# A change to a kernel

A Trainium2 kernel in raw Bass. Each change is traced through the code before it is run; then its result is given, and at the end why.

## The inputs

The reference program's inputs, by name, type and shape:

~~~text
x: float32 [4, 512, 128]
ctx_1024: float32 [4, 77, 128]
itok_BxS_0_1023: int32 [4, 512]
itok_BxS2_0_2047: int32 [4, 77]
mask_Bx1xSxS2_if1: int32 [4, 1, 512, 77]
L0_xattn_W_out: float32 [128, 128]
L0_xattn_b_out: float32 [128]
L0_ffn_W1: float32 [8, 128, 512]
L0_ffn_b1: float32 [8, 512]
L0_ffn_W2: float32 [8, 512, 128]
L0_ffn_b2: float32 [8, 128]
L0_ffn_Wr: float32 [128, 8]
L0_ffn_br: float32 [8]
L1_xattn_W_q: float32 [128, 128]
L1_xattn_b_q: float32 [128]
L1_xattn_W_k: float32 [128, 128]
L1_xattn_b_k: float32 [128]
L1_xattn_W_v: float32 [128, 128]
L1_xattn_b_v: float32 [128]
L1_ffn_router_w: float32 [128, 8]
L1_ffn_router_b: float32 [8]
L1_ffn_sw1: float32 [128, 256]
L1_ffn_sb1: float32 [256]
L1_ffn_sw2: float32 [256, 128]
L1_ffn_sb2: float32 [128]
L1_ffn_rw1: float32 [8, 128, 256]
L1_ffn_rb1: float32 [8, 256]
L1_ffn_rw2: float32 [8, 256, 128]
L1_ffn_rb2: float32 [8, 128]
L2_xattn_q1_w: float32 [128, 128]
L2_xattn_q2_w: float32 [128, 128]
L2_xattn_kv1_w: float32 [256, 128]
L2_xattn_kv2_w: float32 [256, 128]
L2_xattn_proj_w: float32 [128, 128]
L2_xattn_proj_b: float32 [128]
L2_xattn_norm_w: float32 [128]
L2_xattn_lambda_1: float32 [1, 16, 1, 1]
L2_xattn_lambda_2: float32 [1, 16, 1, 1]
L2_ffn_Wg: float32 [128, 8]
L2_ffn_bg: float32 [8]
L2_ffn_W1: float32 [8, 128, 512]
L2_ffn_b1: float32 [8, 512]
L2_ffn_W2: float32 [8, 512, 128]
L2_ffn_b2: float32 [8, 128]
L3_xattn_Wqkv: float32 [384, 128]
L3_xattn_Wout: float32 [128, 128]
L3_xattn_b_out: float32 [128]
L3_xattn_Wgate: float32 [128, 128]
L3_xattn_b_gate: float32 [128]
L3_xattn_gamma: float32 [128]
L3_xattn_beta: float32 [128]
L3_ffn_rms_weight: float32 [128]
L3_ffn_gate_w: float32 [8, 128]
L3_ffn_w1: float32 [8, 448, 128]
L3_ffn_w2: float32 [8, 128, 448]
L3_ffn_w3: float32 [8, 448, 128]
~~~

## The kernel

This version passes the check below. Parts that the changes do not touch are left out, as marked.

~~~python
from contextlib import ExitStack
import numpy as np
import concourse.bass as bass
from concourse import mybir
F32 = mybir.dt.float32
F32R = mybir.dt.float32r
I32 = mybir.dt.int32
U32 = mybir.dt.uint32
ALU = mybir.AluOpType
ACT = mybir.ActivationFunctionType
AX = mybir.AxisListType
P = 128
B, S, K, D = 4, 512, 77, 128
NT = B * S // P
TG = S // P
# ... lines 16 to 18 left out
E = 8
# ... lines 20 to 35 left out
NVB = -(-NBLK // VB)
WIDE = [103, 103, HR * K - 206]
WIDE_AT = [0, 103, 206]
# ... lines 39 to 45 stand in the diff
SPARE_TILES = TILES - 2 * B * S // SLOTS
SORTED = E * REGION + SPARE_TILES * SLOTS
PARAMS = [
    ("ident", 128), ("heads", HR), ("hmask", NBLK * TW), ("wrap", K + P), ("ctxT", B * K), ("ctx", B * D), ("L0x_wo", D), ("L0x_bias", D), ("ones", P),
# ... lines 50 to 74 left out
def build(nc, x_in, par_in, mask_in, w_in, out, sorted_rows_of, sorted_y, q_dram, keys_dram):
# ... lines 76 to 89 left out
    class Signal:
        def __init__(self, role, total):
            sm, base = roles.get(role) or (ctx.enter_context(nc.semaphore(role)), 0)
            self.sem, self.base, self.total = sm, base, total
            roles[role] = (sm, base + total)
        def at(self, n):
            return self.base + n
    def sem(name, total=1):
        return Signal(name, total)
    with ctx:
        X = sb("X", [P, NT, D])
# ... lines 101 to 187 left out
        earlier_sum = sb("earlier_sum", [P, 2, NT + 1, E])
        scales = sb("scales", [P, 2, NT])
# ... lines 190 to 193 left out
        PS = ctx.enter_context(nc.psum_tensor("PS", [P, 8, 512], F32))
        def pc(name, rows=P):
            at, n = COLUMN[name]
            return par[0:rows, at:at + n]
# ... lines 198 to 203 left out
        emptied = {f: plain_sem(f"{f}_rows_emptied") for f in ("L2f", "L3f")}
        stored = plain_sem("stored")
        v_step = plain_sem("vector_step")
# ... lines 207 to 263 left out
        def kv_stage(tag):
# ... lines 265 to 267 left out
            total = first_vb + (NVB if multi else 0) + (tag == "L3x")
# ... lines 269 to 415 left out
            def part(step, **engines):
# ... lines 417 to 432 left out
                v.wait_ge(kv_first["upper"].sem, kv_first["upper"].at(g + 1))
# ... lines 434 to 439 left out
        def norm_stage(tag, x_ready, twice=False, post=None, before=None):
# ... lines 441 to 446 left out
            upper = x_up if tag in ("L0f", "L1f", "L0x") else None
# ... lines 448 to 579 left out
        def proj_stage(tag, xT_ready, ff):
# ... lines 581 to 634 left out
            def lower(v, g):
                c = slice(g * 512, g * 512 + 512)
                v.wait_ge(q_up.sem, q_up.at(g + 1))
                nc.vector.tensor_tensor(x_low[:, c], qb[:, c], x_up[:, c].bitcast(F32), ALU.subtract)\
                    .then_inc(q_ready.sem, 1)
# ... lines 640 to 649 left out
        def key_stage(tag, sets, kv):
# ... lines 651 to 658 left out
            def pool_key_halves(p, st):
# ... lines 660 to 674 left out
            def pool_spread(p, part):
# ... lines 676 to 678 left out
            def pool_keys(p, st):
# ... lines 680 to 683 left out
        def wide_stage(tag, q_ready, kv, nm, lead, frees, route):
# ... lines 685 to 689 left out
            ky = key_stage(tag, sets, kv)
# ... lines 691 to 720 left out
            x_done = sem("x_done", NT)
# ... lines 722 to 771 left out
            def sync(sp):
# ... lines 773 to 800 left out
                def ones(n):
# ... lines 802 to 831 left out
            def tensor(pe):
# ... lines 833 to 850 left out
                def turn(i):
                    pe.wait_ge(rows_ready.sem, rows_ready.at(i + 1))
                    for j in range(TG):
                        last = nc.tensor.transpose(PS[:, bank_of(("turn", i)), j * P:j * P + P], max_rows[:, j, :, :].rearrange("p g c -> p (g c)"), ident)
                    last.then_inc(turn_psum.sem, 1)
                def products(n, h):
# ... lines 857 to 1049 left out
                    nc.scalar.activation(shiftT[:, :], PS[:, bank_of(("turn", i)), :], ACT.Copy).then_inc(shift_ready.sem, 1)
# ... lines 1051 to 1094 left out
            return dict(tensor=tensor, vector=vector, scalar=scalar, pool=pool, pool_early=pool_early, sync=sync, x_done=x_done,
                        products=(prod_ready, 2 * steps))
        def attention_stage(tag, q_ready, q_per, kv, after_nm, route=None, plain_ready=None, own=None):
            kb = kb_of[tag]
            sets = 1
            units = NT
            scale = {"L0x": float(D) ** -0.5, "L3x": 1.0}[tag]
            ky = key_stage(tag, sets, kv)
            kb_ready = ky["ready"]
            scores_ready = sem("scores", units)
# ... lines 1105 to 1118 left out
            x_done = sem("x_done", NT)
            if tag == "L3x":
                g_tanh = sem("gate_tanh", NT)
                diff_ready = sem("attended_less_xn", NT)
                residual = sem("residual", NT)
# ... lines 1124 to 1219 left out
                    nc.tensor.matmul(y, pc("ones"), pc(f"{tag}_bias"), start=True, stop=False)
# ... lines 1221 to 1275 left out
            def vector(v, st):
                def maxima(u, between=None):
                    t = tile_of(u)
                    v.wait_ge(scores_ready.sem, scores_ready.at(u + 1))
# ... lines 1280 to 1309 left out
                def finish(t):
                    v.wait_ge(y_psum.sem, y_psum.at(t + 1))
                    y = PS[:, 7, P:2 * P]
                    if tag == "L3x":
                        v.wait_ge(g_tanh.sem, g_tanh.at(t + 1))
                        nc.vector.tensor_tensor(gdiff[:, t % 2, :], y, xn[:, t, :], ALU.subtract).then_inc(diff_ready.sem, 1)
                    else:
                        nc.vector.tensor_tensor(X[:, t, :], y, X[:, t, :], ALU.add).then_inc(x_done.sem, 1)
                def gate_out(t):
# ... lines 1319 to 1322 left out
                    v.wait_ge(residual.sem, residual.at(t + 1))
                    nc.vector.scalar_tensor_tensor(X[:, t, :], d, 0.5, X[:, t, :], ALU.mult, ALU.add)\
                        .then_inc(x_done.sem, 1)
# ... lines 1326 to 1403 left out
            def pool(p, st):
# ... lines 1405 to 1409 left out
                for t in range(NT):
                    shift(t)
                    if tag == "L3x":
                        p.wait_ge(plain_ready.sem, plain_ready.at(t + 1))
                        nc.gpsimd.tensor_tensor(X[:, t, :], X[:, t, :], xn[:, t, :], ALU.add).then_inc(residual.sem, 1)
# ... lines 1415 to 1421 left out
                    if t in next_lower_at:
                        after_nm["lower"](p, next_lower_at[t])
                    if route:
# ... lines 1425 to 1431 stand in the diff
            exp_ready = sem("exp", B)
            pT_psum = sem("pT_psum", B)
            pT_ready = sem("pT", B)
            o_psum = sem("o_psum", B)
            x_done = sem("x_done", NT)
            def tensor(pe):
                def scores(b):
# ... lines 1439 to 1445 left out
                    last.then_inc(scores_ready.sem, 1)
# ... lines 1447 to 1451 left out
                for b in range(B):
# ... lines 1453 to 1468 left out
                    if b >= 2:
                        pe.wait_ge(x_done.sem, x_done.at(TG * (b - 1)))
# ... lines 1471 to 1476 left out
            def vector(v, st):
                def shift(b):
                    v.wait_ge(scores_ready.sem, scores_ready.at(b + 1))
# ... lines 1480 to 1483 left out
                    nc.vector.tensor_tensor(score[:, b % 2, 0:TG, :], ps, m.unsqueeze(2).to_broadcast([P, TG, K]),
                                            ALU.subtract).then_inc(shifted.sem, 1)
                shift(0)
                for b in range(B):
# ... lines 1488 to 1496 left out
                    for j in range(TG):
                        t = TG * b + j
                        nc.vector.scalar_tensor_tensor(X[:, t, :], PS[:, 4 + b % 2, j * P:j * P + P], r[:, j:j + 1],
                                                       X[:, t, :], ALU.mult, ALU.add).then_inc(x_done.sem, 1)
# ... lines 1501 to 1533 left out
        def route_stage(tag, xT_ready):
# ... lines 1535 to 1538 left out
            wT_psum = sem("wT_psum", 0 if tag == "L3f" else NG)
            wT_ready = sem("wT", 0 if tag == "L3f" else NG)
            b2_psum = sem("b2_psum", 0 if tag == "L3f" else NG)
# ... lines 1542 to 1562 left out
                        nc.tensor.matmul(PS[:, 7, i * P:i * P + P], pc("before"), oh, start=True, stop=True)
                        last = nc.tensor.matmul(PS[:, 7, (2 + i) * P:(3 + i) * P], pc("ones"), oh, start=True, stop=True)
# ... lines 1565 to 1598 left out
            def vector(v, st, middle):
# ... lines 1600 to 1615 left out
                nc.vector.tensor_tensor(pr, lg, over_e(m1), ALU.subtract).then_inc(e_in.sem, 1)
# ... lines 1617 to 1642 left out
                else:
# ... lines 1644 to 1675 left out
                    if tag == "L2f":
                        v.wait_ge(count_psum.sem, count_psum.at(1))
                        before = PS[:, 7, 0:2 * P].rearrange("p (t e) -> p t e", e=E)
# ... lines 1679 to 1690 left out
                        nc.vector.tensor_tensor(work, pos, before, ALU.add).then_inc(v_step, st.one())
# ... lines 1692 to 1729 left out
        def sparse_route(tag, x_ready):
            groups = [(0, 4), (4, 8), (8, 12), (12, 16)]
            parts = {"L2f": groups, "L3f": [(0, 8), (8, 12), (12, 16)]}[tag]
            late = len(groups) - 1
            full = FULL[tag]
            late_banks = {"L2f": (6, 7, 6, 7), "L3f": (0, 1, 2, 3)}[tag]
            last_part = len(parts) - 1
            step_of = {
# ... lines 1738 to 1744 stand in the diff
            def groups_before(t):
                return sum(t1 <= t for _, t1 in groups)
# ... lines 1747 to 1755 left out
            ranks_psum = sem("ranks", len(parts))
# ... lines 1757 to 1760 left out
            totals_psum = sem("totals", 1)
            tiles_ready = sem("tile_places", 1)
            gap_ready = sem("gate_gap", 1)
            exp_ready = sem("gate_exp", 1)
            gates_ready = sem("gates", 1)
            full_psum = sem("full_totals", 1 if full else 0)
            full_ready = sem("full_tile_places", 1 if full else 0)
            full_scattered = sem("full_rows_scattered", 16 * 2 * EARLY if full else 0)
            scattered = sem("rows_scattered", 16 * 2 * (NT - EARLY if full else NT))
            ranks_bank = {}
            def logits_group(u):
                return due("logits", u)
            def ranks_part(u):
                return due("ranks", u)
# ... lines 1775 to 1787 left out
            def tensor_ranks(pe, part, bank):
# ... lines 1789 to 1791 left out
                pe.wait_ge(oh_ready.sem, oh_ready.at(part + 1))
                place = PS[:, bank, 0:2 * n]
                nc.tensor.matmul(place, pc("before"), onehots[:, :, t0:t1, :], start=True, stop=False)
                nc.tensor.matmul(place, pc("ones"), earlier_sum[:, :, t0:t1, :], start=False, stop=False)
                nc.tensor.matmul(place[:, 0:n], pc("ones"), earlier_sum[:, 1, t0:t1, :], start=False, stop=False)
                last = nc.tensor.matmul(place[:, n:2 * n], pc("ones"), earlier_sum[:, 0, t0 + 1:t1 + 1, :], start=False, stop=True)
                if tag == "L2f":
                    within = PS[:, bank, 2 * n:4 * n]
                    nc.tensor.matmul(within, pc("before"), onehots[:, :, t0:t1, :], start=True, stop=False)
# ... lines 1801 to 1807 stand in the diff
                rows_copied(a, g)
            def rows_turned(a, g, bank):
                a.wait_ge(rows_psum.sem, rows_psum.at(g + 1))
                scale = pc("L3f_rms") if tag == "L3f" else 1.0
# ... lines 1812 to 1832 left out
            def apply(v, st, g):
                v.wait_ge(rstd_ready.sem, rstd_ready.at(g + 1))
                for t in range(*groups[g]):
                    nc.vector.tensor_scalar(rows[:, 0, t, 0:D], X[:, t, :], mv[:, t, 0:1], rstd[:, 1 if tag == "L3f" else 0, t:t + 1],
                                            ALU.subtract, ALU.mult).then_inc(rows_ready.sem, 1)
# ... lines 1838 to 1866 left out
            def choose(v, st, part):
# ... lines 1868 to 1870 left out
            def choose_second(v, st, part):
# ... lines 1872 to 1877 left out
                if part == 0:
                    nc.vector.memset(earlier_sum[:, :, 0, :], 0.0).then_inc(v_step, st.one())
                    if t1 == 2 * TG:
                        oh = onehots[:, :, 0:t1, :].rearrange("p a (h j) e -> p a h j e", h=2)
                        total = earlier_sum[:, :, 1:t1 + 1, :].rearrange("p a (h j) e -> p a h j e", h=2)
                        nc.vector.tensor_copy(total[:, :, :, 0, :], oh[:, :, :, 0, :]).then_inc(v_step, st.one())
# ... lines 1884 to 1900 left out
            def place(v, st, part, bank):
# ... lines 1902 to 1905 left out
                v.wait_ge(ranks_psum.sem, ranks_psum.at(part + 1))
# ... lines 1907 to 1913 left out
                v.wait_ge(ranks_read.sem, ranks_read.at(part + 1))
# ... lines 1915 to 1968 left out
            def pool_scatter(p, part, which):
                t0, t1 = parts[part]
                n = t1 - t0
                p.wait_ge(emptied[tag], 16 * (E + 1))
                p.wait_ge(ids_ready.sem, ids_ready.at(1))
                p.wait_ge(second_ready.sem, second_ready.at(groups_before(t1)))
                p.wait_ge(places_ready.sem, places_ready.at(part + 1))
                for k in which:
                    i, t = k // n, t0 + k % n
                    nc.gpsimd.indirect_dma_start(sorted_x, bass.IndirectOffsetOnAxis(ap=row_at[:, i * NT + t:i * NT + t + 1], axis=0),
                                                 rows[:, i, t, :], None).then_inc((full_scattered if full and t < EARLY else scattered).sem, 16)
# ... lines 1980 to 1993 left out
                nc.tensor.matmul(PS[:, late_banks[3], 0:2 * E], pc("ones"), earlier_sum[:, :, NT, :], start=True, stop=True)\
# ... lines 1995 to 2001 left out
            def late_choose(v, st):
                read_logits(v, st, late, late_banks[1])
                choose(v, st, last_part)
                choose_second(v, st, last_part)
                nc.vector.tensor_tensor(gate[:, 2, :], top[:, 1, :], top[:, 0, :], ALU.subtract).then_inc(gap_ready.sem, 1)
# ... lines 2007 to 2012 stand in the diff
                tile_table(v, st)
                gates(v, st)
# ... lines 2015 to 2021 left out
            def tile_list(v, st, start, gap, first, n, ready, out):
# ... lines 2023 to 2033 left out
                if first is None:
                    nc.vector.scalar_tensor_tensor(place_of, pc("tile_number")[:, 0:n], float(SLOTS), place_of, ALU.mult, ALU.add).then_inc(v_step, st.one())
                else:
                    nc.vector.tensor_tensor(place_of, first, place_of, ALU.add).then_inc(v_step, st.one())
                v.wait_ge(v_step, st.n)
                nc.vector.tensor_copy(out, tile_sums[:, :, 0:n]).then_inc(ready.sem, 1)
# ... lines 2040 to 2046 stand in the diff
                nc.vector.scalar_tensor_tensor(n_rows, total[:, 1, :], -float(SLOTS), counts[:, 4, 0:E], ALU.add, ALU.add).then_inc(v_step, st.one())
                v.wait_ge(v_step, st.n)
                pairs = compared[:, 0:E * E].rearrange("p (e k) -> p e k", e=E)
                nc.vector.tensor_tensor(pairs, n_rows.unsqueeze(2).to_broadcast([P, E, E]),
                                        pc("thresholds").rearrange("p (e k) -> p e k", e=E), ALU.is_ge).then_inc(v_step, st.one())
                v.wait_ge(v_step, st.n)
                nc.vector.tensor_reduce(n_full, pairs, AX.X, ALU.add).then_inc(v_step, st.one())
                v.wait_ge(v_step, st.n)
                nc.vector.tensor_scalar(gap, n_full, -float(SLOTS), float(REGION), ALU.mult, ALU.add).then_inc(v_step, st.one())
                sums_over_experts(v, st, n_full, start)
                tile_list(v, st, start, gap, None, full, full_ready, full_at[:, :, :])
                nc.vector.tensor_scalar(start, start, float(full), None, ALU.min).then_inc(v_step, st.one())
                nc.vector.memset(taken[:, E:E + 1], 0.0).then_inc(v_step, st.one())
                v.wait_ge(v_step, st.n)
                nc.vector.tensor_tensor(taken[:, 0:E], start[:, 1:E + 1], start[:, 0:E], ALU.subtract).then_inc(v_step, st.one())
                v.wait_ge(v_step, st.n)
                nc.vector.tensor_scalar(region_gap[:, :], taken[:, 1:E + 1], float(SLOTS), float(REGION), ALU.mult, ALU.add).then_inc(v_step, st.one())
                nc.vector.tensor_scalar(tile_from[:, :], pc("tile_number"), taken[:, 0:1], float(SLOTS), ALU.add, ALU.mult).then_inc(v_step, st.one())
                v.wait_ge(v_step, st.n)
            def tile_table(v, st):
                v.wait_ge(totals_psum.sem, totals_psum.at(1))
                total = PS[:, late_banks[3], 0:2 * E].rearrange("p (a e) -> p a e", a=2)
                n_rows, n_tiles, gap, start = counts[:, 0, 0:E], counts[:, 1, 0:E], counts[:, 2, 0:E], counts[:, 3, :]
                nc.vector.tensor_copy(counts[:, 4, 0:E], total[:, 0, :]).then_inc(v_step, st.one())
                v.wait_ge(v_step, st.n)
                nc.vector.tensor_tensor(n_rows, counts[:, 4, 0:E], total[:, 1, :], ALU.add).then_inc(v_step, st.one())
# ... lines 2073 to 2079 left out
                if full:
                    nc.vector.scalar_tensor_tensor(gap, n_tiles, -float(SLOTS), region_gap[:, :], ALU.mult, ALU.add).then_inc(v_step, st.one())
                    nc.vector.tensor_tensor(n_rows, n_tiles, taken[:, 0:E], ALU.subtract).then_inc(v_step, st.one())
# ... lines 2083 to 2085 left out
                else:
                    nc.vector.tensor_scalar(gap, n_tiles, -float(SLOTS), float(REGION), ALU.mult, ALU.add).then_inc(v_step, st.one())
                    sums_over_experts(v, st, n_tiles, start)
                    tile_list(v, st, start, gap, None, TILES, tiles_ready, tile_at[:, :, :])
            def gates(v, st):
# ... lines 2091 to 2109 left out
                nc.vector.tensor_tensor(w2, ratio, work, ALU.mult).then_inc(v_step, st.one())
                v.wait_ge(v_step, st.n)
                nc.vector.tensor_tensor(w1, work, rank_in[:, 0, :], ALU.mult).then_inc(v_step, st.one())
# ... lines 2113 to 2121 stand in the diff
                        ranks_read=ranks_read, tensor_rows=tensor_rows, tensor_logits=tensor_logits, tensor_ranks=tensor_ranks,
                        scalar_rows=scalar_rows, vector_start=vector_start, vector_between=vector_between, vector_middle=vector_middle, vector_step=vector_step, vector_step_first=vector_step_first, vector_inside=vector_inside, due=due, pool_power=pool_power, pool_scatter=pool_scatter,
                        pool_tile=pool_tile, pool_tail=pool_tail, late=dict(tensor=late_tensor, scalar=late_scalar, vector=late_vector, pool=late_pool),
# ... lines 2125 to 2127 left out
                        late_choose=late_choose, late_place=late_place, tile_table=tile_table, gates=gates,
                        late_power=lambda p: pool_power(p, late), late_scatter=late_scatter,
                        full_ready=full_ready, full_scattered=full_scattered,
                        tiles_ready=tiles_ready, gates_ready=gates_ready, scattered=scattered)
        def sparse_stage(tag, ro, kv=None, after_nm=None, keys=None, before=None):
            kv_parts = kv["parts"] if kv else {}
            def kv_part(engine, step, *args):
                f = kv_parts.get(engine, {}).get(step)
# ... lines 2136 to 2141 stand in the diff
            mats = 2 if gated else 1
            halves = (halves_3 if gated else halves_2)[:, :].rearrange("p (b m u h) -> p b m u h", b=2, m=mats, u=2)
            sorted_x = sorted_rows_of[tag]
            x_slots, y_slots, pack_slots, y_back = tile_rows[tag], tile_out[tag], packs[tag], returned[tag]
            y_bank, x_bank = (6, 7) if gated else (4, 3)
            h_banks = (0, 1, 2) if gated else (0, 1, 2, 5)
# ... lines 2148 to 2155 left out
            xT_psum = sem("tile_xT_psum", TILES)
            xT_up = sem("tile_xT_upper", TILES)
            xT_low = sem("tile_xT_lower", TILES)
            w_up_ready = sem("tile_w_upper", TILES)
            w_low = [sem(f"tile_w_lower{m}", TILES) for m in range(mats)]
            h_psum = sem("tile_h_psum", TILES * chunks)
            s_ready = sem("tile_silu", TILES * chunks if gated else 0)
            h_ready = sem("tile_h_gated" if gated else "tile_h", TILES * chunks)
            y_psum = sem("tile_y_psum", TILES)
            y_ready = sem("tile_y_biased" if not gated else "tile_y", TILES)
            residual = sem("moe_residual", NT if gated else 0)
            x_done = sem("moe_x_done", NT)
# ... lines 2168 to 2170 left out
            def second(i):
# ... lines 2172 to 2177 left out
            def sync(sp):
# ... lines 2179 to 2195 left out
                if full:
# ... lines 2197 to 2204 left out
                    sp.wait_ge(ro["full_scattered"].sem, ro["full_scattered"].at(16 * 2 * EARLY))
# ... lines 2206 to 2212 left out
                    sp.wait_ge(ro["scattered"].sem, ro["scattered"].at(16 * 2 * (NT - EARLY)))
# ... lines 2214 to 2217 left out
                else:
# ... lines 2219 to 2222 left out
                    sp.wait_ge(ro["scattered"].sem, ro["scattered"].at(16 * 2 * NT))
# ... lines 2224 to 2242 left out
            def tensor(pe):
                def turn(i):
                    pe.wait_ge(x_slot_loaded[i % 8].sem, x_slot_loaded[i % 8].at(16 * (i // 8 + 1)))
                    if i:
                        pe.wait_ge(xT_low.sem, xT_low.at(i))
                    for j in range(2):
                        last = nc.tensor.transpose(PS[:, x_bank, j * P:j * P + P], x_slots[:, i % 8, j, 0:D], ident)
                    last.then_inc(xT_psum.sem, 1)
                def hidden(i):
                    for m in range(mats):
                        pe.wait_ge(w_low[m].sem, w_low[m].at(i + 1))
                    pe.wait_ge(xT_low.sem, xT_low.at(i + 1))
                    up, low = (xT_slots[:, i % 2, u, :] for u in range(2))
                    for k in range(chunks):
                        n = i * chunks + k
                        if n >= n_banks:
                            pe.wait_ge(h_ready.sem, h_ready.at(n - n_banks + 1))
                        for m in range(mats):
                            w_up, w_low_half = (halves[:, i % 2, m, u, k * rows:(k + 1) * rows] for u in range(2))
                            dst = PS[0:rows, 3 * m + h_banks[n % n_banks], 0:SLOTS]
                            nc.tensor.matmul(dst, w_up, up, start=True, stop=False)
                            nc.tensor.matmul(dst, w_up, low, start=False, stop=False)
                            last = nc.tensor.matmul(dst, w_low_half, up, start=False, stop=True)
                        last.then_inc(h_psum.sem, 1)
                def output(i):
# ... lines 2268 to 2270 left out
                    w2 = second(i)
                    for j in range(2):
                        for k in range(chunks):
# ... lines 2274 to 2288 stand in the diff
                        turn(i + 2)
                    if i + 1 < TILES and i + 1 != full:
                        hidden(i + 1)
                    output(i)
                    if i == full - 1:
                        turn(full)
                        turn(full + 1)
                        hidden(full)
                    kv_part("tensor", i, pe)
            def scalar(a, st):
                def upper(i):
                    a.wait_ge(xT_psum.sem, xT_psum.at(i + 1))
                    if i >= 2:
                        a.wait_ge(h_psum.sem, h_psum.at(chunks * (i - 1)))
                    scale = pc("L3f_rms") if gated else 1.0
                    nc.scalar.activation(xT_slots[:, i % 2, 0, :], PS[:, x_bank, 0:SLOTS], ACT.Copy, scale=scale)\
                        .then_inc(xT_up.sem, 1)
                def upper_weights(i):
                    a.wait_ge(pack_loaded[i % 4].sem, pack_loaded[i % 4].at(16 * (i // 4 + 1)))
                    if i >= 2:
                        a.wait_ge(h_psum.sem, h_psum.at(chunks * (i - 1)))
                    for m, w in enumerate(firsts(i)):
                        nc.scalar.activation(halves[:, i % 2, m, 0, :], w, ACT.Copy)\
                            .then_inc(*((w_up_ready.sem, 1) if m == mats - 1 else (a_step, st.one())))
                def activate(i):
                    for k in range(chunks):
                        n = i * chunks + k
                        a.wait_ge(h_psum.sem, h_psum.at(n + 1))
                        if gated:
                            if n >= 3:
                                a.wait_ge(h_ready.sem, h_ready.at(n - 2))
                            nc.scalar.activation(gact[0:rows, n % 3, :], PS[0:rows, n % 3, 0:SLOTS], act).then_inc(s_ready.sem, 1)
                            continue
                        if k == 0 and i >= 2:
                            a.wait_ge(y_psum.sem, y_psum.at(i - 1))
                        nc.scalar.activation(hT[0:rows, i % 2, k, 0:SLOTS], PS[0:rows, h_banks[n % n_banks], 0:SLOTS], act,
# ... lines 2325 to 2334 stand in the diff
                for i in range(TILES):
                    kv_part("scalar", i, a, st)
                    if i + 2 < TILES:
                        if i + 2 not in (full, full + 1):
                            upper(i + 2)
# ... lines 2340 to 2358 stand in the diff
                    nc.scalar.dma_start(y_back[:, 1, TG * g:TG * g + TG, :], y_rows(1, g)).then_inc(y_back_loaded[g].sem, 16)
                a.wait_ge(ro["gates_ready"].sem, ro["gates_ready"].at(1))
# ... lines 2361 to 2365 left out
            def vector(v, st):
                def lower(i):
                    v.wait_ge(xT_up.sem, xT_up.at(i + 1))
                    up, low = xT_slots[:, i % 2, 0, :].bitcast(F32), xT_slots[:, i % 2, 1, :]
                    if gated:
                        nc.vector.scalar_tensor_tensor(low, PS[:, x_bank, 0:SLOTS], pc("L3f_rms"), up, ALU.mult, ALU.subtract)\
                            .then_inc(xT_low.sem, 1)
                    else:
                        nc.vector.tensor_tensor(low, PS[:, x_bank, 0:SLOTS], up, ALU.subtract).then_inc(xT_low.sem, 1)
                def lower_weights(i):
                    m = mats - 1
                    v.wait_ge(w_up_ready.sem, w_up_ready.at(i + 1))
                    nc.vector.tensor_tensor(halves[:, i % 2, m, 1, :], firsts(i)[m], halves[:, i % 2, m, 0, :].bitcast(F32), ALU.subtract)\
                        .then_inc(w_low[m].sem, 1)
                def multiply(i):
                    for k in range(chunks):
                        n = i * chunks + k
                        v.wait_ge(s_ready.sem, s_ready.at(n + 1))
                        if k == 0 and i >= 2:
# ... lines 2385 to 2406 stand in the diff
                for i in range(TILES):
                    if i + 2 < TILES:
# ... lines 2409 to 2418 stand in the diff
                            v.wait_ge(y_scattered[i % 4].sem, y_scattered[i % 4].at(32 * (i // 4)))
                        nc.vector.tensor_tensor(y_slots[:, i % 4, :, :], PS[:, y_bank, 0:2 * D].rearrange("p (j d) -> p j d", j=2),
                                                biases(i)[1].unsqueeze(1).to_broadcast([P, 2, D]), ALU.add).then_inc(y_ready.sem, 1)
                    if i == full - 1:
                        lower_weights(full)
# ... lines 2424 to 2430 stand in the diff
                    for g in range(NG):
                        combine(v, st, g)
            def combine(v, st, g):
# ... lines 2434 to 2440 left out
                nc.vector.tensor_tensor(X[:, c, :], X[:, c, :], y_back[:, 1, c, :], ALU.add).then_inc(x_done.sem, TG)
            def pool(p, st):
                def lower_weights(i):
                    if gated:
# ... lines 2445 to 2459 stand in the diff
                        nc.gpsimd.indirect_dma_start(sorted_y, bass.IndirectOffsetOnAxis(ap=at, axis=0), y_slots[:, i % 4, j, :], None,
                                                     bounds_check=2 * B * S - 1, oob_is_err=False).then_inc(y_scattered[i % 4].sem, 16)
                    if i == 6 and kv and kv["pool"]:
                        kv["pool"](p, st)
                    if i == 15 and kv:
                        keys["halves"](p, st)
# ... lines 2466 to 2470 left out
        def ffn_stage(tag, nm, ro, kv=None, after_nm=None):
# ... lines 2472 to 2480 left out
            n_e, chunks, rows, gated = c["experts"], c["chunks"], c["rows"], c["gated"]
# ... lines 2482 to 2484 left out
            h_ready = sem("h_gated" if gated else "h", steps * chunks)
            x_split = sem("x_lower", NG)
            w_split = sem("w_halves", n_e)
            upper, halves = split_space(tag)
# ... lines 2489 to 2511 left out
            def tensor(pe):
                if tag == "L0f":
                    pe.wait_ge(par_in_2, 16)
                def hidden(n, ks=range(chunks)):
                    hidden_of(pe, n, ks)
                def output(n):
                    e = n // NG
                    if n % NG == 0:
                        pe.wait_ge(w_loaded[tag][w_third(tag, e)], 48 if gated else 32)
# ... lines 2521 to 2601 left out
            def vector(v, st):
# ... lines 2603 to 2620 left out
                v.wait_ge(ro["w_ready"].sem, ro["w_ready"].at(1))
# ... lines 2622 to 2655 left out
            def lower(p, g):
                p.wait_ge(upper_ready.sem, upper_ready.at(g + 1))
                p.wait_ge(logits_read.sem, logits_read.at(g + 1))
                cols = slice(g * 512, g * 512 + 512)
                nc.gpsimd.tensor_tensor(x_low[:, cols], xnT[:, cols], upper[:, cols].bitcast(F32), ALU.subtract)\
                    .then_inc(x_split.sem, 1)
# ... lines 2662 to 2690 left out
        stages.append(dict(vector=constants_vector, pool=constants_pool))
# ... lines 2692 to 2696 left out
        stages.append(dict(tensor=tensor_start))
        def after(sm, base=0):
# ... lines 2699 to 2707 left out
        for layer in range(4):
            tag = f"L{layer}x"
            next_norm = {}
            if layer == 0:
                kv = kv_stage(tag)
                nm = norm_stage(tag, x_ready)
                kv_first.update(upper=nm["upper_ready"], q_ready=sem("x_lower", NG))
# ... lines 2715 to 2860 left out
            if layer < 2:
                nm = norm_stage(tag, x_ready, before="attention")
                next_norm.update(nm)
                ro = route_stage(tag, nm["ready"])
                if tag == "L0f":
                    add(dict(pool=ro["pool_clear"]))
                ff = ffn_stage(tag, nm, ro, kv, norm_after_ffn)
                next_norm.update(route_tensor=ro["tensor"], lower=ff["lower"], hidden=ff["hidden"], split_weights=ff["split_weights"])
                if tag == "L0f":
                    add(dict(pool=ff["pool_early"]))
                if tag in ("L0f", "L1f",):
                    add(dict(vector=nm["vector"], pool=nm["pool"]))
                else:
# ... lines 2874 to 2880 stand in the diff
            x_ready = after(ff["x_done"], ff["base"])
        block = ctx.enter_context(nc.Block())
        @block.sync
        def _(sp):
            sync_program(sp, ff["x_done"], x_dones, sparse_syncs)
# ... lines 2886 to 2908 left out
def bilinear(n_in, n_out):
# ... lines 2910 to 2912 left out
    at = (np.arange(n_out, dtype=np.float64) + 0.5) * inv - 0.5
    x = np.abs(at[None, :] - np.arange(n_in, dtype=np.float64)[:, None]) / kernel_scale
    w = np.maximum(0.0, 1.0 - x)
    total = w.sum(axis=0, keepdims=True)
# ... lines 2917 to 2919 left out
def tables():
# ... lines 2921 to 2943 left out
    before = np.arange(P)[:, None] < np.arange(P)[None, :]
# ... lines 2945 to 2947 left out
    for i, (at, w) in enumerate(zip(WIDE_AT, WIDE)):
        head_cols[0:w, i] = head_of[at:at + w, None] == np.arange(32)[None, :] // HD
    return dict(minus_head=minus_head, head_cols=head_cols.reshape(P, -1), ident=np.eye(P), heads=heads.reshape(P, RG, HR).sum(axis=1), headsc=heads * float(HD) ** -0.5, hmask=hmask, wrap=wrap, before=before, ones=np.ones((P, P)), cos=cos, sin=sin, tbias=tb,
                iota=np.tile(np.arange(E), (P, 1)), thresholds=np.tile(SLOTS * np.arange(E), (P, E)),
                earlier=np.tile((np.arange(E)[None, :] < np.arange(E + 1)[:, None]).reshape(1, -1), (P, 1)),
                tile_number=np.tile(np.arange(TILES), (P, 1)), region_start=np.tile(REGION * np.arange(E), (P, 1)),
                row_ids=np.arange(2 * NT)[None, :] // NT * NT * P + np.arange(2 * NT)[None, :] % NT + NT * np.arange(P)[:, None])
def rotated_rows(w):
    return np.concatenate([w.reshape(H, 2, HD // 2, D)[:, 1:2], w.reshape(H, 2, HD // 2, D)[:, 0:1]], axis=1).reshape(D, D)
def kernel(**inp):
# ... lines 2958 to 2992 left out
    for name, (at, n) in COLUMN.items():
# ... lines 2994 to 2997 left out
    def second(w, n):
# ... lines 2999 to 3002 left out
        at = 0
# ... lines 3004 to 3028 left out
    sorted_rows_of = {f: nc.dram_tensor(f"{f}_sorted_x", (SORTED, ROW), F32).ap() for f in ("L2f", "L3f")}
# ... lines 3030 to 3037 left out
~~~

## The check

Each version is built for the chip and then run in the instruction-level simulator with its race detector on. The run must end, and the outputs must be finite and agree with the reference within bounds. A version can fail by a data race, a semaphore race, a deadlock, NaN or inf, wrong values, a read of memory that it has not written, or a refusal by the build. The simulator fills memory that was never written with NaN and refuses most reads of bytes that still belong to an earlier tile. The race detector takes semaphore waits and drains, with what follows from them, as order. Queue order serves between TensorE's matmuls and transposes, except in the row-tile case below; on another engine it does not order a compute instruction's write after an earlier compute instruction's read, whatever the distance. It also counts as data races, when nothing orders them, two engines on one PSUM bank and 32-partition quadrant, reads included; two matmuls from different row tiles of one tiling mode into one bank and quadrant; and two Pool instructions in which different Q7 cores both read or both write the same 16 partitions, the cores being counted from each operand's start partition. A wait on an engine's compute instruction covers its earlier compute instructions. Most reads of SBUF or PSUM bytes last written under another tensor's name are refused, padding included.

## Change 1, to the kernel above

~~~diff
--- before.py
+++ after.py
@@ -39,7 +39,7 @@
 SLOTS = 256
 EARLY = NT - TG
 TILES = 2 * B * S // SLOTS + E - 1
-FULL = {"L2f": 2 * EARLY * P // SLOTS - E + 1, "L3f": 0}
+FULL = {f: 2 * EARLY * P // SLOTS - E + 1 for f in ("L2f", "L3f")}
 ROW = D + 1
 NO_ROW = 2 * B * S + 1
 REGION = B * S + SLOTS
@@ -1425,7 +1425,8 @@
                         route["pool_tile"](p, st, t)
                 if tag == "L3x":
                     route["pool_tail"](p)
-            return dict(tensor=tensor, vector=vector, scalar=scalar, pool=pool, pool_keys=ky["whole"], pool_key_halves=ky["halves"], pool_spread=ky["spread"], x_done=x_done)
+            return dict(tensor=tensor, vector=vector, scalar=scalar, pool=pool, pool_keys=ky["whole"], pool_key_halves=ky["halves"], pool_spread=ky["spread"], x_done=x_done,
+                        products=(scores_ready, units))
         def single_stage(tag, q_ready, kv, after_nm, nm, pj):
             scores_ready = sem("scores", B)
             shifted = sem("shifted", B)
@@ -1738,7 +1739,7 @@
                 "L2f": dict(statistics=(8, 14, 20, 26), apply=(9, 15, 21), rows=(9, 15, 21), logits=(10, 16, 22), read=(10, 16, 22),
                             choose=(10, 16, 22), second=(11, 17, 22), ranks=(12, 18, 23), place=(13, 19, 23)),
                 "L3f": dict(statistics=(6, 10, 14, 18), apply=(7, 11, 15), logits=(8, 12, 16), read=(9, 13, 17),
-                            choose=(13, 17), second=(13, 17), ranks=(13, 17), place=(14, 19)),
+                            choose=(13, 17), second=(13, 17), ranks=(13, 17), place=(14, 18)),
             }[tag]
             def due(step, u):
                 return step_of[step].index(u) if u in step_of[step] else None
@@ -1801,7 +1802,7 @@
                     last = nc.tensor.matmul(within, pc("ones"), earlier_sum[:, :, t0:t1, :], start=False, stop=True)
                 last.then_inc(ranks_psum.sem, 1)
                 if full and t1 == EARLY:
-                    nc.tensor.matmul(PS[:, bank + 1, 0:2 * E], pc("ones"), earlier_sum[:, :, EARLY, :], start=True, stop=True)\
+                    nc.tensor.matmul(PS[:, bank, 256:256 + 2 * E], pc("ones"), earlier_sum[:, :, EARLY, :], start=True, stop=True)\
                         .then_inc(full_psum.sem, 1)
             def scalar_rows(a, g, bank):
                 rows_turned(a, g, bank)
@@ -2007,6 +2008,7 @@
             def late_place(v, st):
                 place(v, st, last_part, late_banks[2])
             def late_vector(v, st):
+                full_table(v, st)
                 apply(v, st, late)
                 late_choose(v, st)
                 late_place(v, st)
@@ -2040,7 +2042,7 @@
             def full_table(v, st):
                 part = [t1 for _, t1 in parts].index(EARLY)
                 v.wait_ge(full_psum.sem, full_psum.at(1))
-                total = PS[:, ranks_bank[part] + 1, 0:2 * E].rearrange("p (a e) -> p a e", a=2)
+                total = PS[:, ranks_bank[part], 256:256 + 2 * E].rearrange("p (a e) -> p a e", a=2)
                 n_rows, n_full, gap, start = counts[:, 0, 0:E], counts[:, 1, 0:E], counts[:, 2, 0:E], counts[:, 3, :]
                 nc.vector.tensor_copy(counts[:, 4, 0:E], total[:, 0, :]).then_inc(v_step, st.one())
                 v.wait_ge(v_step, st.n)
@@ -2113,9 +2115,9 @@
                 v.wait_ge(v_step, st.n)
                 nc.vector.tensor_tensor(w2, w2, rank_in[:, 1, :], ALU.mult).then_inc(gates_ready.sem, 1)
             def late_pool(p, st):
+                pool_scatter(p, 1, range(2))
                 pool_power(p, late)
-                pool_scatter(p, 1, range(2 * TG))
-                late_scatter(p)
+                pool_scatter(p, 1, range(2, 2 * TG))
             def late_scatter(p):
                 pool_scatter(p, last_part, range(2 * (parts[-1][1] - parts[-1][0])))
             return dict(logits_group=logits_group, ranks_part=ranks_part, rows_read=rows_read, logits_read=logits_read,
@@ -2136,6 +2138,7 @@
                 if f:
                     f(*args)
             full = FULL[tag]
+            late_inside = tag == "L2f"
             c = FFNS[tag]
             chunks, rows, act, gated = c["chunks"], c["rows"], c["act"], c["gated"]
             hid = chunks * rows
@@ -2274,15 +2277,15 @@
                             last = nc.tensor.matmul(PS[:, y_bank, j * P:j * P + P], hT[0:rows, i % 2, k, j * P:j * P + P],
                                                     w2[:, k, :], start=k == 0, stop=k == chunks - 1)
                     last.then_inc(y_psum.sem, 1)
-                if full:
-                    pe.wait_ge(before["x_done"].sem, before["x_done"].at(NT))
+                pe.wait_ge(before["x_done"].sem, before["x_done"].at(NT))
+                if late_inside:
                     ro["late_rows"](pe)
                 turn(0)
-                if full:
+                if late_inside:
                     ro["late_logits"](pe)
                 turn(1)
                 hidden(0)
-                if full:
+                if late_inside:
                     ro["late_ranks"](pe)
                 for i in range(TILES):
                     if i + 2 < TILES and i + 2 not in (full, full + 1):
@@ -2325,10 +2328,10 @@
                                              bias=biases(i)[0][:, k:k + 1]).then_inc(h_ready.sem, 1)
                 upper_weights(0)
                 upper_weights(1)
-                if full:
+                if late_inside:
                     ro["late_turned"](a)
                 upper(0)
-                if full:
+                if late_inside:
                     ro["late_copied"](a)
                 upper(1)
                 activate(0)
@@ -2340,19 +2343,20 @@
                             upper_weights(i + 2)
                     if i + 1 < TILES and i + 1 != full:
                         activate(i + 1)
-                    if i == full - 1:
-                        ro["scalar_gates"](a)
-                        upper_weights(full)
-                        upper_weights(full + 1)
-                        upper(full)
-                        upper(full + 1)
-                        activate(full)
                     if gated:
                         a.wait_ge(y_psum.sem, y_psum.at(i + 1))
                         if i >= 4:
                             a.wait_ge(y_scattered[i % 4].sem, y_scattered[i % 4].at(32 * (i // 4)))
                         nc.scalar.activation(y_slots[:, i % 4, :, :], PS[:, y_bank, 0:2 * D].rearrange("p (j d) -> p j d", j=2), ACT.Copy)\
                             .then_inc(y_ready.sem, 1)
+                    if i == full - 1:
+                        if late_inside:
+                            ro["scalar_gates"](a)
+                        upper_weights(full)
+                        upper_weights(full + 1)
+                        upper(full)
+                        upper(full + 1)
+                        activate(full)
                 for i in range(4):
                     a.wait_ge(y_scattered[i].sem, y_scattered[i].at(32 * per_pack[i]))
                 for g in range(NG):
@@ -2385,22 +2389,22 @@
                             v.wait_ge(y_psum.sem, y_psum.at(i - 1))
                         nc.vector.tensor_tensor(hT[0:rows, i % 2, k, 0:SLOTS], gact[0:rows, n % 3, :],
                                                 PS[0:rows, 3 + n % 3, 0:SLOTS], ALU.mult).then_inc(h_ready.sem, 1)
-                if gated:
+                def residual_scales():
                     nc.vector.tensor_scalar(scales[:, 0, :], rstd[:, 0, :], 1.0, None, ALU.add).then_inc(v_step, st.one())
                     nc.vector.tensor_tensor(scales[:, 1, :], mv[:, :, 0], rstd[:, 0, :], ALU.mult).then_inc(v_step, st.one())
                     v.wait_ge(v_step, st.n)
-                    for t in range(NT):
-                        nc.vector.tensor_scalar(X[:, t, :], X[:, t, :], scales[:, 0, t:t + 1], scales[:, 1, t:t + 1], ALU.mult, ALU.subtract)\
-                            .then_inc(residual.sem, 1)
+                def scale_residual(t):
+                    nc.vector.tensor_scalar(X[:, t, :], X[:, t, :], scales[:, 0, t:t + 1], scales[:, 1, t:t + 1], ALU.mult, ALU.subtract)\
+                        .then_inc(residual.sem, 1)
                 lower_weights(0)
                 lower_weights(1)
-                if full:
+                if late_inside:
                     ro["late_apply"](v, st)
                 lower(0)
-                if full:
+                if late_inside:
                     ro["late_choose"](v, st)
                 lower(1)
-                if full:
+                if late_inside:
                     ro["late_place"](v, st)
                 if gated:
                     multiply(0)
@@ -2409,10 +2413,14 @@
                         if i + 2 not in (full, full + 1):
                             lower(i + 2)
                             lower_weights(i + 2)
-                    if full and i == 1:
+                    if late_inside and i == 1:
                         ro["tile_table"](v, st)
-                    if gated and i + 1 < TILES:
+                    if gated and i + 1 < TILES and i + 1 != full:
                         multiply(i + 1)
+                    if gated and i == 2:
+                        residual_scales()
+                    if gated and 0 <= i - 3 < NT:
+                        scale_residual(i - 3)
                     if not gated:
                         v.wait_ge(y_psum.sem, y_psum.at(i + 1))
                         if i >= 4:
@@ -2424,7 +2432,10 @@
                         lower_weights(full + 1)
                         lower(full)
                         lower(full + 1)
-                        ro["gates"](v, st)
+                        if late_inside:
+                            ro["gates"](v, st)
+                        if gated:
+                            multiply(full)
                     kv_part("vector", i, v, st)
                 if gated:
                     v.wait_ge(residual.sem, residual.at(NT))
@@ -2445,15 +2456,14 @@
                         p.wait_ge(w_up_ready.sem, w_up_ready.at(i + 1))
                         nc.gpsimd.tensor_tensor(halves[:, i % 2, 0, 1, :], firsts(i)[0], halves[:, i % 2, 0, 0, :].bitcast(F32),
                                                 ALU.subtract).then_inc(w_low[0].sem, 1)
-                if full:
+                if late_inside:
                     ro["late_power"](p)
                 lower_weights(0)
                 lower_weights(1)
+                ro["late_scatter"](p)
                 for i in range(TILES):
                     if i + 2 < TILES and i + 2 not in (full, full + 1):
                         lower_weights(i + 2)
-                    if full and i == 0:
-                        ro["late_scatter"](p)
                     p.wait_ge(y_ready.sem, y_ready.at(i + 1))
                     for j in range(2):
                         at = x_slots[:, i % 8, j, D:D + 1].bitcast(U32)
@@ -2874,7 +2884,7 @@
                     add({k: nm[k] for k in ("vector", "scalar", "pool")})
             else:
                 ff = sparse_stage(tag, route, kv, norm_after_ffn, keys, at)
-                if not FULL[tag]:
+                if layer == 3:
                     add(route["late"])
                 sparse_syncs.append(ff["sync"])
             add(ff)
~~~

### Trace

1. Hunks in order.
   - `FULL` becomes the same for both tags. With B*S = 2048, NT = 16, TG = 4, EARLY = 12, SLOTS = 256, E = 8: 2*12*128/256 - 8 + 1 = 5. `FULL["L3f"]` goes 0 to 5, and TILES = 23.
   - `attention_stage` returns `products=(scores_ready, 16)`.
   - L3f `place` steps go (14, 19) to (14, 18).
   - The full-totals matmul moves from `PS[:, bank + 1, 0:16]` to `PS[:, bank, 256:272]`.
   - `late_vector` begins with `full_table`.
   - `full_table` reads `PS[:, ranks_bank[part], 256:272]`.
   - `late_pool` splits part 1's scatter into 2 + 6 and drops `late_scatter`.
   - The sparse stage gets `late_inside`, an unconditional wait of the tensor queue on `x_done`, a reordered scalar block at i == full - 1, per-tile residual scaling on VectorE, `multiply(full)`, and an unconditional `late_scatter` before the pool loop.
   - The final hunk tests `layer == 3` instead of `not FULL[tag]`.

2. Counts of `full_scattered`. Total 16*2*12 = 384. L3f parts are (0,8), (8,12), (12,16). Part 0 gives 16 scatters with t < 12, part 1 gives 2 + 6 = 8: 24 scatters, 24*16 = 384, if part 0 is scattered whole in unprinted lines. Part 2 gives 8 with t >= 12: 8*16 = 128 = 16*2*(16-12). The two wait values match.

3. Could the pool deadlock against VectorE in the late stage? `late_pool` first needs `places_ready.at(2)` and `second_ready` at `groups_before(12)` = 3. Both come from steps 16 and 18, ahead of `late_vector`. Then `pool_power(p, late)` feeds `apply(v, st, late)`. `full_table` waits only for `full_psum`, incremented in part 1's `tensor_ranks`. No cycle. `late_scatter` now sits in the sparse stage after `lower_weights(0)`, `lower_weights(1)`, which wait on scalar's `upper_weights`; those wait for pack loads only at i < 2. Closed on printed lines.

4. Does the gated loop hang around full = 5? At i = 3 tensor skips `turn(5)`, runs `hidden(4)`, `output(3)`. At i = 4 it runs `output(4)`, then `turn(5)`, `turn(6)`, `hidden(5)`.
   Scalar at i = 4: the y copy gives `y_ready` 5, then `upper_weights(5)` (needs `h_psum` at chunks*4), `upper_weights(6)` (chunks*5, hidden(4)), `upper(5)`, `upper(6)`, `activate(5)`. `turn(6)` needs `xT_low.at(6)`, which is VectorE's `lower(5)`. VectorE runs `lower_weights(5)`, `lower_weights(6)`, `lower(5)`, `lower(6)`, `multiply(5)`.
   Pool waits `y_ready.at(5)`, now incremented before `activate(5)`, so it can move on. Pool's `lower_weights(5)` at full - 1 would be in left-out lines 2466 to 2470; not decided here. At i = 5 tensor runs `turn(7)`, `hidden(6)`, and VectorE `multiply(6)`. The order agrees.

5. Residual scaling: `scale_residual(i - 3)` runs for i = 3..18, t = 0..15, 16 increments; `residual` has total NT = 16. `residual_scales` at i = 2 ends with `v.wait_ge(v_step, st.n)`, so `scales` has landed before the scalar operand is read. The final `residual.at(NT)` wait is met. Closed.

6. Stale `region_gap` or `taken` for L3f? `tile_table` under `if full` reads them, and `full_table` writes them first in `late_vector`, ending with a wait on `v_step`. If `late_vector` still calls `tile_table` and `gates` (printed context shows both), the values exist. Closed.

7. Columns of the moved totals. Part 1 of L3f has 4 tiles, n = 4*8 = 32: `place` covers 0:64. L2f's part (8,12) has n = 32 as well: `place` 0:64 and `within` 64:128. Part 0 of L3f uses 0:128. Columns 256:272 are disjoint and inside the 512-column bank. The new matmul has `start=True`, which clears has_written bits of the whole bank but no data; the place and within groups have already issued their last matmul. Data survives.

8. Who else is in that bank while the moved matmul writes it? The tensor queue issues
   `last.then_inc(ranks_psum.sem, 1)`
   and only afterwards
   `nc.tensor.matmul(PS[:, bank, 256:256 + 2 * E], ...).then_inc(full_psum.sem, 1)`.
   VectorE's `place` does `v.wait_ge(ranks_psum.sem, ranks_psum.at(part + 1))`, which is the step that hands it the ranks in the same `bank`. That wait reaches `last` and what precedes it, not the matmul issued after it. The old code wrote `bank + 1`, so those two accesses were in different banks.
   The Trainium skill's PSUM page says a TensorE write and a VectorE access in one bank and quadrant collide even at disjoint columns. All 128 partitions are written, so all four quadrants meet.

9. Does some other wait cover the moved matmul? For L2f, EARLY's part has index 2, with `ranks` step 23 and `place` step 23 too. The printed wait in front of the read is `ranks_psum.at(3)`. A wait on `full_psum` or on a later tensor instruction would order the matmul first. `full_table` is the printed holder of `full_psum.at(1)`; where L2f calls it relative to `place` is left out.
   For L3f, `place` of part 1 is due at 18, while `full_table` is in `late_vector`, which `add(route["late"])` puts after the attention stage. So `full_psum` comes later than the read there. A wait on attention's `y_psum` between steps 17 and 18 might cover the L3f case by accident; those lines are left out. L2f's same-step pair has less room for such cover.

10. Does the reverse direction hold? `full_table` reads the bank after `full_psum`. For L3f the late tensor work needs `rows_ready` from `apply`, issued after `full_table`, and that chain protects the late banks and then `turn(0)`. Any tensor write to the ranks bank in the tail steps after 17 would be guarded by `ranks_read` at most, not by the `full_table` read. The bank number is left out, so this is a further possible conflict of the same kind.

11. `products=(scores_ready, units)`: 16 is the total of `sem("scores", units)`, so a wait at it can be met. Its use is in left-out sync lines, and what the loads overwrite cannot be seen.

12. Weighing. Counts, slot order and the split of the scatters hold. The fault met first is the moved totals matmul: it writes the bank that `place` is released to read by an increment one instruction earlier. The forecast is a PSUM bank conflict between TensorE and VectorE, reported as a data race, most likely at L2f's part 2, step 23. The remaining doubt is an unseen wait that orders the matmul before the read.

Verdict before the run: it fails with a data race (chance of passing: 25 in 100).

### Result

The version failed with a data race.

~~~text
PsumBankConflict: PSUM bank conflict (core 0): DVE READ(PS) and the earlier PE WRITE(PS) both use PSUM bank 4, partitions 0-31, and nothing orders them: the earlier instruction is PE instruction #2817 and engine DVE is only synchronized with PE instructions through #2816.
Prior Instruction I-5558 :  PE Matmult out=[dt.float32@PS_set+2304:[[4096, 128], [1, 16]]] in=[dt.float32@earlier_sum_set+96:[[272, 128], [136, 2], [1, 8]], dt.float32@par_set+1710:[[7112, 128], [1, 128]]] start_tensor_calc=True stop_tensor_calc=True tile_size=(128, 128) tile_position=(0, 0)  update:S[full_totals]++1
Current Instruction I-10257 : DVE TensorTensor wait:S[ranks]>=3 out=[dt.float32@picks_set+192:[[384, 128], [96, 2], [1, 32]]] in=[dt.float32@PS_set+2112:[[4096, 128], [1, 64]], dt.float32@onehots_set+64:[[256, 128], [128, 2], [1, 32]]] op=AluOpType.mult  update:S[vector_step]++1
~~~

## Trying a fix

Step 8 found this fault: PE #2817 writes `PS` at 2304, bank 4 column 256; the DVE read at 2112, column 64, awaits only `ranks` 3, PE #2816. Waiting on `full_psum` and copying totals in `place` also shortens the exposure in step 10.

~~~diff
--- before.py
+++ after.py
@@ -1906,4 +1906,7 @@
                 work = picks[:, 0:2, 0:t1 - t0, :]
                 v.wait_ge(ranks_psum.sem, ranks_psum.at(part + 1))
+                if full and parts[part][1] == EARLY:
+                    v.wait_ge(full_psum.sem, full_psum.at(1))
+                    nc.vector.tensor_copy(counts[:, 3:5, 0:E], PS[:, bank, 256:256 + 2 * E].rearrange("p (a e) -> p a e", a=2)).then_inc(v_step, st.one())
                 if tag == "L2f":
                     within = picks[:, 2:4, 0:t1 - t0, :]
@@ -2041,11 +2044,7 @@
                 nc.vector.tensor_copy(out, tile_sums[:, :, 0:n]).then_inc(ready.sem, 1)
             def full_table(v, st):
-                part = [t1 for _, t1 in parts].index(EARLY)
-                v.wait_ge(full_psum.sem, full_psum.at(1))
-                total = PS[:, ranks_bank[part], 256:256 + 2 * E].rearrange("p (a e) -> p a e", a=2)
                 n_rows, n_full, gap, start = counts[:, 0, 0:E], counts[:, 1, 0:E], counts[:, 2, 0:E], counts[:, 3, :]
-                nc.vector.tensor_copy(counts[:, 4, 0:E], total[:, 0, :]).then_inc(v_step, st.one())
-                v.wait_ge(v_step, st.n)
-                nc.vector.scalar_tensor_tensor(n_rows, total[:, 1, :], -float(SLOTS), counts[:, 4, 0:E], ALU.add, ALU.add).then_inc(v_step, st.one())
+                v.wait_ge(v_step, st.n)
+                nc.vector.scalar_tensor_tensor(n_rows, counts[:, 3, 0:E], -float(SLOTS), counts[:, 4, 0:E], ALU.add, ALU.add).then_inc(v_step, st.one())
                 v.wait_ge(v_step, st.n)
                 pairs = compared[:, 0:E * E].rearrange("p (e k) -> p e k", e=E)
~~~

The added wait puts PE #2817 before every read that `place` makes after it. The totals are then kept in `counts`, so `full_table` no longer touches the bank after `place`. The message shows `place` preceding `full_table` for L2f, since `full_totals` was not yet awaited. Remaining risks are an unseen use of `counts` between the two, and a later fault in the unrun L3f stage. A pass is more likely than not. Chance of passing: 68 in 100.

The patched version deadlocked.

~~~text
DeadlockException: Deadlock detected!
simulate(): machine quiescent with 6 timeline(s) still parked — deadlock:
  Core 0: PE waits for PL, PL waits for ACT, ACT waits for PE.
  Core 0: PE is stuck at I-7603 (EventSemaphore, just before kernel.py:2265): tile_w_lower0 (Sem241) is 28 and must be >= 29. PL I-14726 (TensorTensor, kernel.py:2456) would add 1, but PL is stuck at it; 15 more instructions would add to it.
  Core 0: PL is stuck at I-14726 (TensorTensor, kernel.py:2456): tile_w_upper (Sem240) is 30 and must be >= 31. ACT I-13493 (Activation, kernel.py:2313) would add 1, but comes 12 instructions after I-13476, where ACT is stuck; 15 more instructions would add to it.
[cut]
~~~

### A second try, on top of the first

The bank conflict is gone; a second fault that it hid now shows. `FULL` set to 5 for L3f set it off. L2f counted `tile_w_lower0` to 23, so PE's 29 is L3f's sixth lower half, in `hidden(5)`; 28 covers tiles 0 to 4. `tile_w_upper` at 30 covers tiles 0 to 6, while PL asks for 31, tile 7. Its loop skips `lower_weights` for `full` and `full + 1` and nothing issues them later: one increment plus 15 more are 16, tiles 7 to 22. ACT likely stands in `activate(5)`, awaiting PE; the message is cut. VectorE and ScalarE issue tiles 5 and 6 at `i == full - 1`; Pool needs the same there. After the scatters of tile 4 is right, because ScalarE sets `y_ready` for it before `upper_weights(full)`.

~~~diff
--- before.py
+++ after.py
@@ -2469,4 +2469,7 @@
                         nc.gpsimd.indirect_dma_start(sorted_y, bass.IndirectOffsetOnAxis(ap=at, axis=0), y_slots[:, i % 4, j, :], None,
                                                      bounds_check=2 * B * S - 1, oob_is_err=False).then_inc(y_scattered[i % 4].sem, 16)
+                    if i == full - 1:
+                        lower_weights(full)
+                        lower_weights(full + 1)
                     if i == 6 and kv and kv["pool"]:
                         kv["pool"](p, st)
~~~

Pool now issues tiles 5 and 6 in order, which brings `tile_w_lower0` to its 23 increments for L3f and releases `hidden(5)`. The upper weights of both tiles need only `hidden(3)` and `hidden(4)`, which PE issues earlier, so no new cycle arises. For L2f the calls do nothing, as `lower_weights` on Pool tests `gated`. What remains is a race or a wait in the unseen loads of the later L3f tiles, a moderate doubt. Chance of passing: 77 in 100.

The patched version passed the check.

The check passed, so both faults are gone, in the simulator; the patched version was not run on a chip. The patch cures them, but VectorE's part (8, 12) in `place` now waits for the totals matmul and issues a copy ahead of its other reads of the bank. Keeping the totals in `counts` early was not tested alone, and its safety rests on left-out lines. "need only `hidden(3)` and `hidden(4)`" is false: `upper_weights` also waits for `pack_loaded`.

## Why change 1 failed

The deciding rule for the first fault, in the check and in the Trainium skill's PSUM page, is per bank and 32-partition quadrant, so disjoint columns do not help. Before the change the matmul wrote `bank + 1`, so it did not share the bank that `place` reads. A chip is exposed too: that page says the hardware does not arbitrate, raises `PSUM_COLLISION` and mostly gives colliding readers wrong data, if the two overlap in time (not run).

The second fault follows another rule. A wait such as `w_low[m].at(i + 1)` counts increments, so the increments for tiles 5 and 6, which Pool's loop skips, have to come before Pool waits for tile 7: ScalarE's `upper_weights(7)` waits for `hidden(5)`, and that needs Pool's half of tile 5. Before the change `FULL["L3f"]` was 0, and the gated Pool loop skipped no tile past its first two, which are issued ahead of it.

The trace in hindsight. The forecast was right about the first fault. Step 8 decided it: the wait "reaches `last` and what precedes it, not the matmul issued after it". Step 9 placed it at L2f's part index 2, and the result settles its doubt for L2f: no unseen wait covered the pair. Whether one covers the L3f case is shown by no run. Step 4 went wrong: it left Pool's `lower_weights(5)` undecided and still ended "The order agrees", where the second run deadlocked because Pool lacked tiles 5 and 6. Step 12's "Counts, slot order and the split of the scatters hold" fails with it. Steps 2, 3, 4, 9, 10 and 11 rested partly on left-out lines, so step 3's "Closed on printed lines" goes too far: what `pool_power` waits for is not printed. Step 10's possible later conflict on the `full_table` read is not shown by any run: the patched version takes that read out of `full_table`.

To carry over. When a matmul's output is moved into a PSUM bank that another engine already reads, check that the reader's wait covers the last matmul into the bank, since disjoint columns do not separate accesses in one bank and quadrant; and when a loop is made to skip tiles, check that each engine issues them elsewhere.
